# Linear attention layer followed by a top-two mixture of experts

A Trainium2 kernel in raw Bass, and a series of changes to it. Each change is traced through the code, then its result is given.

Token tiles are normalised and each token is routed to two experts; the tiles are processed as 16 pairs by an attention that multiplies feature matrices instead of scoring every token pair. PE does the matmuls and transposes into eight PSUM banks, ACT the exponentials, ReLU and rounded copies, DVE the reductions, masks and routing arithmetic, and Pool the constants and the indirect scatter of rows into `slots_x`. Thirteen pairs run first. Then 43 expert units, 28 of two tiles and 15 of one, pass through six rotating input buffers, and each operand of `up` is split into a high and a low part for three products. Every order between engines is a hand-placed semaphore count, and `settle` makes DVE wait for its own previous result.

## The inputs

The reference program's inputs, by name, type and shape:

~~~text
L0_attn_x: float32 [16, 256, 128]
L0_attn_w_qkv: float32 [128, 384]
L0_attn_w_out: float32 [128, 128]
L0_attn_b_out: float32 [128]
L0_attn_proj: float32 [16, 8, 32]
L0_ffn_router_w: float32 [8, 128]
L0_ffn_router_b: float32 [8]
L0_ffn_temperature: float32 [1]
L0_ffn_wg: float32 [8, 128, 256]
L0_ffn_wp: float32 [8, 128, 256]
L0_ffn_wo: float32 [8, 256, 128]
~~~

## The kernel

This version passes the check below. Parts that the changes do not touch are left out, as marked.

~~~python
from contextlib import ExitStack
import concourse.bass as bass
from concourse import mybir
F32 = mybir.dt.float32
F32R = mybir.dt.float32r
I32 = mybir.dt.int32
ALU = mybir.AluOpType
ACT = mybir.ActivationFunctionType
AX_X = mybir.AxisListType.X
P = 128
LN_EPS = 1e-5
DEN_EPS = 1e-6
GATE_EPS = 1e-8
SQRT_TABLE = "sqrt_and_others"
EXP_LN_TABLE = "natural_log_exp_and_others"
def build_program(nc, x, wqT, wkT, wv, w_out, b_out, proj, router_wT, router_b, temperature, w_expert, out):
    D = wv.shape[0]
    NT = x.shape[1] // D
    NB = NT // 2
    HEADS, F = 16, proj.shape[1]
    HD = D // HEADS
    E = router_wT.shape[1]
    FF = w_expert.shape[2] // 3
    FC = FF // P
    FEAT = HEADS * F
    CH = FEAT // P
    HC = HEADS // CH
    VC = HC * HD
    AUG = VC + HC
    TOPK = 2
    ST = 256
    SLOT_TILES = (NT * P * TOPK - E) // ST + E
    FULL = (NT * P * TOPK // P - E) // 2
    HALVES = (NT * P * TOPK + E * (P - 1)) // P - 2 * FULL
    UNITS = FULL + HALVES
    RETURNS = 2 * FULL + HALVES
    LOOP = 6
    GROUP = 4
    NG = NT // GROUP
    BY_ACT = 2
    EARLY = 13
    FLIGHT = 4
    SETTLED = 24
    YR = 16
    POOL_GROUPS = (1, 4)
    UP = 3
    CONSTS = 14
    DX = D + 16
    SPARE = SLOT_TILES * ST
    ROWS = SPARE + ST
    TOKENS = NT * P
    slots_x = nc.dram_tensor("slots_x", [ROWS, DX], F32, kind="Internal").ap()
    units = nc.dram_tensor("units", [UNITS, 2], I32, kind="Internal").ap()
    rows_y = nc.dram_tensor("rows_y", [SLOT_TILES * ST + TOPK * TOKENS, D], F32, kind="Internal").ap()
    with ExitStack() as ctx:
        def sb(name, shape, dt=F32):
            return ctx.enter_context(nc.sbuf_tensor(name, shape, dt))
        def sem(name):
            return ctx.enter_context(nc.semaphore(name))
        ident = sb("ident", [P, P])
        ones = sb("ones", [P, P])
        earlier = sb("earlier", [P, P])
        earlier_r, ones_r = sb("earlier_r", [P, P], F32R), sb("ones_r", [P, P], F32R)
        head_of_row = sb("head_of_row", [P, HEADS])
        chunk_mask = sb("chunk_mask", [P, AUG])
        choice_keep = sb("choice_keep", [P, NT, E])
        unit_lines = sb("unit_lines", [P, 2])
        scan_keep = sb("scan_keep", [P, E, NT])
        spare_row = sb("spare_row", [P, RETURNS])
        eps_tile = sb("eps_tile", [P, 1])
        acc = sb("acc", [P, NT, D])
        xn = sb("xn", [P, NT, DX])
# ... lines 73 to 93 left out
        qT_sb = [sb(f"qT_sb{h}", [P, CH * P]) for h in range(2)]
        den = sb("den", [P, 2 * CH, HC])
        inv_den = sb("inv_den", [P, 2 * CH, HC])
        att = sb("att", [P, 2 * P])
        attT = sb("attT", [P, 2 * P])
        W = NT * E
        scores = sb("scores", [P, W])
        row_max, row_sum, row_ln = (sb(n, [P, NT]) for n in ("row_max", "row_sum", "row_ln"))
        row_shift, row_exp, row_log = (sb(n, [P, W]) for n in ("row_shift", "row_exp", "row_log"))
        col_negmax, col_sum, col_share = (sb(n, [P, 1]) for n in ("col_negmax", "col_sum", "col_share"))
        col_exp, col_scaled = (sb(n, [P, 2 * P]) for n in ("col_exp", "col_scaled"))
        col_inv, row_inv = col_exp[:, 0:P], row_ln
        gate_exp = sb("gate_exp", [P, W])
        gate_sum, gate_inv = (sb(n, [P, NT]) for n in ("gate_sum", "gate_inv"))
        top = [sb(f"top{k}", [P, NT]) for k in range(TOPK)]
        chosen = [sb(f"chosen{k}", [P, W]) for k in range(TOPK)]
        how_many = sb("how_many", [P, W])
        mask = sb("mask", [P, W], F32R)
        top_sum, top_inv = sb("top_sum", [P, NT]), sb("top_inv", [P, NT])
        second_weight = sb("second_weight", [P, NT])
        prefix, start = (sb(n, [P, E, NT]) for n in ("prefix", "start"))
        position, picked = sb("position", [P, W]), [sb(f"picked{k}", [P, W]) for k in range(TOPK)]
        padded_i, whole_i = sb("padded_i", [P, E], I32), sb("whole_i", [P, E], I32)
# ... lines 117 to 138 left out
        bank = [ctx.enter_context(nc.psum_tensor(f"bank{i}", [P, 512], F32)) for i in range(8)]
        V_BANK, Z_BANK, QT_BANK, KV_BANK, ROUTE_BANK = 0, 1, 5, 6, 7
        XT_BANK, UP_BANK, Y_BANK = 0, 2, 6
        ND = CH * AUG
# ... lines 143 to 148 left out
        stats_done, moments_done, std_done, rstd_done, shift_done = (
            sem(n) for n in ("stats_done", "moments_done", "std_done", "rstd_done", "shift_done"))
        xn_by_pool, xn_by_act = sem("xn_by_pool"), sem("xn_by_act")
        xnT_ready, xnT_copied, scores_ready, base_added = (
            sem(n) for n in ("xnT_ready", "xnT_copied", "scores_ready", "base_added"))
        diag_ready, w_feat_ready, w_feat_copied = sem("diag_ready"), sem("w_feat_ready"), sem("w_feat_copied")
        w_feat_split, xnT_rounded, xnT_split = sem("w_feat_split"), sem("xnT_rounded"), sem("xnT_split")
        z_ready, z_negmax, z_shifted, feat_ready = (
            sem(n) for n in ("z_ready", "z_negmax", "z_shifted", "feat_ready"))
        v_ready, v_copied, ones_set, kv_ready, kv_masked = (
            sem(n) for n in ("v_ready", "v_copied", "ones_set", "kv_ready", "kv_masked"))
        qT_ready, qT_copied, nd_ready, den_step, att_ready = (
            sem(n) for n in ("qT_ready", "qT_copied", "nd_ready", "den_step", "att_ready"))
# ... lines 162 to 188 left out
        N_FEATURE_WEIGHTS, N_WEIGHTS = 3, 5
        def routing_tile(j):
            return (j % 2) * NB + j // 2
        def by_tile(t):
            return t[:, :].rearrange("p (i e) -> p i e", e=E)
        def by_expert(t):
            return t[:, :].rearrange("p (e i) -> p i e", e=E)
        def wide(t, n):
            return t[:, :].unsqueeze(2).broadcast_to([P, t.shape[1], n])
        def over_tiles(t, n):
            return t[:, :].unsqueeze(1).broadcast_to([P, n, t.shape[1]])
        def xnT(j):
            return v_aug[:, j, 0:P]
        def xnT_group(g):
            return v_aug[:, g * GROUP:(g + 1) * GROUP, 0:P]
        def v_group(g):
            return v_aug[:, g * GROUP:(g + 1) * GROUP, :].rearrange("p j (c a) -> p (j c) a", a=AUG)
        def by_token_tile(t):
            return t.rearrange("p (j d) -> p j d", d=P)
        def v_bank(g):
            return bank[(KV_BANK, V_BANK)[g % 2]]
        def qT_bank(h):
            return (QT_BANK, ROUTE_BANK)[h]
        def by_half(t):
            return t.rearrange("p (h c) -> p h c", h=2)
        def late(v, n):
            return not isinstance(v, int) or v >= n
        def attend_early(step):
            for b in range(EARLY):
                step(b, b // 2, b % 2, tail=b > 0)
# ... lines 219 to 224 left out
        def ahead(n, q, r):
            return LOOP * q + r + n, q + (r + n) // LOOP, (r + n) % LOOP
        def kv_bank(b):
            return bank[Z_BANK if isinstance(b, int) and b == NB - 1 else KV_BANK]
        def nd(b):
            return kv_bank(b)[:, ND:ND + 2 * CH * AUG].rearrange("p (c a) -> p c a", a=AUG)
        def xT_bank(r):
            return bank[XT_BANK + r % 2][:, 0:ST]
        def up_bank(half, r):
            return bank[UP_BANK + 2 * half + r % 2]
        def y_bank(r, t):
            return bank[Y_BANK + r % 2][:, t * D:(t + 1) * D]
# ... lines 237 to 245 left out
        DVE_GROUPS = tuple(g for g in range(NG) if g not in POOL_GROUPS)
# ... lines 247 to 255 left out
            tiles = acc[:, g * GROUP:(g + 1) * GROUP, :].rearrange("p j d -> p (j d)")
            engine.tensor_tensor(tiles, y_plane(k, g), tiles, ALU.add).then_inc(added, 1)
        def exists(k):
            return not isinstance(k, int) or k < UNITS
        def halves(k):
            return 2 if not isinstance(k, int) or k < FULL else 1
        def first_half(k):
            return 2 * k if k < FULL else FULL + k
        def by_chunk(t, k):
            return t.rearrange("p (c s) -> p c s", c=FC)[:, :, 0:halves(k) * P]
        def experts(engine, step):
            for k in range(LOOP):
                step(k // LOOP, k % LOOP)
# ... lines 269 to 276 left out
        def _(sp):
            for g in range(NG):
                cols = slice(g * GROUP * D, (g + 1) * GROUP * D)
                sp.dma_start(acc[:, g * GROUP:(g + 1) * GROUP, :].rearrange("p j d -> p (j d)"),
                             x[:, cols]).then_inc(x_landed[g], 16)
            for dst, src in ((wv_sb[:, :], wv), (w_out_sb[:, :], w_out), (b_out_sb[:, :], b_out.broadcast_to([P, D])),
                             (router_b_sb[:, :], router_b.broadcast_to([P, E])),
                             (temp_sb[:, :], temperature.broadcast_to([P, 1]))):
                sp.dma_start(dst, src).then_inc(weights_landed, 16)
            sp.wait_ge(zeros_set, 1)
            ZR = ROWS // P
            for r in range(0, ZR, 2):
# ... lines 289 to 307 left out
            def expert_step(q, r):
                weights, rows = ahead(LOOP - 1, q, r), ahead(LOOP - 1, q, r)
                if exists(weights[0]) and late(weights[0], LOOP):
                    read_unit(weights[0])
                    load_weights(*weights)
                    load_rows(*rows)
# ... lines 314 to 342 left out
        def _(pool):
            def row_after(k, first, end):
                pool.iota(xn[:, first:end, D], pattern=[[1, end - first]], base=SPARE + k * TOKENS + first,
                          channel_multiplier=NT, allow_small_or_imprecise_dtypes=True).then_inc(meta_set, 1)
            def second_choice(first, end, part):
                for i in range(FLIGHT):
                    pool.wait_ge(scattered[i], 16 * (end // FLIGHT))
                row_after(1, first, end)
                halves = slice(first // 2, end // 2)
                pool.tensor_copy(in_token_order(xn, D + 1)[:, :, halves], in_routing_order(second_weight)[:, :, halves])\
                    .then_inc(meta_set, 1)
                pool.wait_ge(meta_set, 3 + 2 * part)
            pool.memset(head_of_row[:, :], 1.0).then_inc(head_set, 1)
            pool.memset(eps_tile[:, :], LN_EPS).then_inc(consts_set, 1)
            pool.memset(ones[:, :], 1.0).then_inc(consts_set, 1)
            pool.wait_ge(head_set, 1)
            pool.affine_select(out=head_of_row[:, :], in_=head_of_row[:, :], compare_op=ALU.is_ge, fill=0.0, base=0,
                               pattern=[[-HD, HEADS]], channel_multiplier=1).then_inc(head_set, 1)
            pool.memset(zeros, 0.0).then_inc(zeros_set, 1)
            pool.wait_ge(head_set, 2)
            pool.affine_select(out=head_of_row[:, :], in_=head_of_row[:, :], compare_op=ALU.is_ge, fill=0.0,
                               base=HD - 1, pattern=[[HD, HEADS]], channel_multiplier=-1).then_inc(head_set, 1)
            pool.memset(ident[:, :], 0.0).then_inc(zeros_set, 1)
            pool.memset(xn[:, :, D:DX], 0.0).then_inc(zeros_set, 1)
            pool.memset(earlier[:, :], 1.0).then_inc(zeros_set, 1)
            pool.memset(scan_keep[:, :, :], 1.0).then_inc(zeros_set, 1)
            pool.memset(choice_keep[:, :, :], 1.0).then_inc(zeros_set, 1)
            pool.wait_ge(zeros_set, 6)
            pool.affine_select(out=ident[:, :], in_=ident[:, :], compare_op=ALU.not_equal, fill=1.0, base=0,
                               pattern=[[-1, P]], channel_multiplier=1).then_inc(ident_set, 1)
            pool.affine_select(out=earlier[:, :], in_=earlier[:, :], compare_op=ALU.is_ge, fill=0.0, base=-1,
                               pattern=[[1, P]], channel_multiplier=-1).then_inc(consts_set, 1)
            pool.wait_ge(consts_set, 3)
            pool.tensor_copy(earlier_r[:, :], earlier[:, :]).then_inc(consts_set, 1)
            pool.tensor_copy(ones_r[:, :], ones[:, :]).then_inc(consts_set, 1)
            row_after(0, 0, NT)
            pool.iota(spare_row[:, :], pattern=[[P, RETURNS]], base=0, channel_multiplier=1,
                      allow_small_or_imprecise_dtypes=True).then_inc(consts_set, 1)
            pool.memset(scan_keep[:, :, 0:1], 0.0).then_inc(consts_set, 1)
            pool.memset(choice_keep[:, :, 0:1], 0.0).then_inc(consts_set, 1)
            pool.iota(unit_lines[:, 0:1], pattern=[[0, 1]], base=0, channel_multiplier=ST,
                      allow_small_or_imprecise_dtypes=True).then_inc(consts_set, 1)
            pool.iota(unit_lines[:, 1:2], pattern=[[0, 1]], base=FULL * P, channel_multiplier=P,
                      allow_small_or_imprecise_dtypes=True).then_inc(consts_set, 1)
            pool.memset(shift_of_part[:, 2 * E:2 * E + 1], float(2 * ROWS)).then_inc(consts_set, 1)
            pool.memset(expert_step_of_part[:, :], 1.0).then_inc(consts_set, 1)
            pool.wait_ge(consts_set, CONSTS - 2)
            pool.memset(expert_step_of_part[:, E - 1:E], float(1 - E)).then_inc(consts_set, 1)
            pool.memset(expert_step_of_part[:, 2 * E - 1:2 * E], 0.0).then_inc(consts_set, 1)
            for g in range(NG):
                pool.wait_ge(rstd_done, g + 1)
# ... lines 394 to 398 left out
            for g in range(NG):
                cols = slice(g * GROUP * P, (g + 1) * GROUP * P)
                pool.wait_ge(xnT_copied, g + 1)
                pool.tensor_copy(by_token_tile(xnT_high[:, cols]), xnT_group(g)).then_inc(xnT_rounded, 1)
                pool.wait_ge(xnT_rounded, g + 1)
                pool.tensor_tensor(by_token_tile(xnT_low[:, cols]), xnT_group(g), by_token_tile(xnT_high[:, cols].bitcast(F32)),
# ... lines 405 to 410 left out
            def half_tile(n):
                return n // 2, slice(n % 2 * D // 2, (n % 2 + 1) * D // 2)
            def add_xn(n):
                j, cols = half_tile(n)
                pool.tensor_tensor(acc[:, j, cols], acc[:, j, cols], xn[:, j, cols], ALU.add).then_inc(base_added, 1)
            def add_bias(n):
                j, cols = half_tile((n + 4 * (EARLY - 1)) % (2 * NT))
                pool.tensor_tensor(acc[:, j, cols], acc[:, j, cols], b_out_sb[:, cols], ALU.add).then_inc(bias_added, 1)
            pool.wait_ge(weights_landed, 16 * N_WEIGHTS)
            pool.wait_ge(xn_by_pool, NG)
# ... lines 421 to 425 left out
            for n in range(3):
# ... lines 427 to 429 left out
                to = to[:, :].rearrange("p (i e) -> p i e", e=half)
                pool.tensor_tensor(to, parts[:, :, 0:half], parts[:, :, half:2 * half], ALU.add).then_inc(gates_summed, 1)
                parts = to
            pool.wait_ge(gates_summed, 3)
            pool.tensor_scalar(gate_sum[:, :], gate_sum[:, :], GATE_EPS, None, ALU.add).then_inc(gates_summed, 1)
            for g in range(NG - 2, NG):
                set_ones(g)
            pool.wait_ge(gates_inverted, 1)
            pool.wait_ge(meta_set, 1)
            for k in range(TOPK):
                pool.tensor_tensor(top[k][:, :], top[k][:, :], gate_inv[:, :], ALU.mult).then_inc(shares_step, 1)
            pool.wait_ge(shares_step, TOPK)
            pool.tensor_scalar(top_sum[:, :], top[0][:, :], GATE_EPS, None, ALU.add).then_inc(shares_step, 1)
            pool.wait_ge(shares_step, TOPK + 1)
            pool.tensor_tensor(top_sum[:, :], top_sum[:, :], top[1][:, :], ALU.add).then_inc(shares_step, 1)
            pool.wait_ge(top_inverted, 1)
            pool.tensor_tensor(in_token_order(xn, D + 1), in_routing_order(top[0]), in_routing_order(top_inv), ALU.mult)\
                .then_inc(weights_set, 1)
            pool.tensor_tensor(second_weight[:, :], top[1][:, :], top_inv[:, :], ALU.mult).then_inc(weights_set, 1)
            pool.wait_ge(zeros_landed, 16 * (ROWS // P // 2))
            pool.wait_ge(weights_set, TOPK)
            add_xn(0)
            for k in range(TOPK):
                pool.wait_ge(slots_ready, k + 1)
                for j in range(NT):
                    i = routing_tile(j)
                    n = k * NT + j
                    if k == 1 and j == 0:
                        second_choice(0, SETTLED, 0)
                    if k == 1 and j == SETTLED:
                        second_choice(SETTLED, NT, 1)
                    if n >= FLIGHT:
                        pool.wait_ge(scattered[n % FLIGHT], 16 * (n // FLIGHT))
                    if n >= 1:
                        add_xn(n)
                    pool.indirect_dma_start(slots_x, bass.IndirectOffsetOnAxis(slot_i[k][:, i:i + 1], 0),
                                            xn[:, j, :], None).then_inc(scattered[n % FLIGHT], 16)
            spent = [t[:, :] for t in (scores, row_shift, row_exp, row_log, col_exp, col_scaled, gate_exp, how_many, position,
                                       *picked, *chosen)] + [scan_keep[:, :, :].rearrange("p e i -> p (e i)")]
            def fill_gap(n):
                if n < 2 * NT:
                    add_bias(n)
                else:
                    pool.tensor_tensor(spent[n - 2 * NT][:, 0:D // 2], b_out_sb[:, 0:D // 2], b_out_sb[:, D // 2:D], ALU.add)
# ... lines 474 to 491 left out
        def _(pe):
            def feature_weights():
                pe.wait_ge(feature_weights_landed, 16 * N_FEATURE_WEIGHTS)
                pe.wait_ge(diag_ready, 1)
                diag = proj_diag[:, :, :].rearrange("p h f -> p (h f)")
                pe.matmul(bank[2][:, :], wkT_sb[:, :], diag, start=True, stop=True).then_inc(w_feat_ready, 1)
                pe.matmul(bank[3][:, :], wqT_sb[:, :], diag, start=True, stop=True).then_inc(w_feat_ready, 1)
            def keep_warm(n, free_bank):
                for _ in range(n):
                    pe.matmul(bank[free_bank][:, 0:P], ones[:, :], ones[:, :], start=True, stop=True)
# ... lines 502 to 528 left out
            def z(n, f):
                if n == 0:
                    pe.wait_ge(xnT_split, f // 2 + 1)
                if late(f, 1):
                    pe.wait_ge(z_shifted, 4 * f + n - 3)
                to, half, qk = bank[Z_BANK + n][:, :], n % 2, n // 2
                pe.matmul(to, xT(xnT_high, f, half), w_feat_high[:, qk, :], start=True, stop=False)
                pe.matmul(to, xT(xnT_high, f, half), w_feat_low[:, qk, :], start=False, stop=False)
                pe.matmul(to, xT(xnT_low, f, half), w_feat_high[:, qk, :], start=False, stop=True).then_inc(z_ready, 1)
# ... lines 538 to 545 left out
            def kv(b, par):
                pe.wait_ge(feat_ready, 4 * b + 2)
                pe.wait_ge(v_copied, NG - 1 if b == 0 else NG)
                pe.wait_ge(ones_set, b // 2 + 1)
                if isinstance(b, int) and b == NB - 1:
                    pe.wait_ge(z_shifted, 4 * b + 1)
                elif late(b, 1):
                    pe.wait_ge(att_ready, b)
                if isinstance(b, int) and b == EARLY:
                    pe.wait_ge(y_scaled, UNITS)
                for c in range(CH):
                    for h in range(2):
                        mm = pe.matmul(kv_bank(b)[:, c * AUG:(c + 1) * AUG], feat[par][h][:, c * P:(c + 1) * P],
                                       v_aug[:, 2 * b + h, c * AUG:(c + 1) * AUG], start=(h == 0), stop=(h == 1))
                mm.then_inc(kv_ready, 1)
            def qT(h, b, par):
                pe.wait_ge(feat_ready, 4 * b + 3 + h)
                if h == 1:
                    pe.wait_ge(positions_set, 1)
                    if late(b, 1):
                        pe.wait_ge(qT_copied, 2 * b)
                elif late(b, 2):
                    pe.wait_ge(acc_added, b - 1)
                for c in range(CH):
                    mm = pe.transpose(bank[qT_bank(h)][:, c * P:(c + 1) * P],
                                      feat[par][2 + h][:, c * P:(c + 1) * P], ident[:, :])
                mm.then_inc(qT_ready, 1)
            def numden(b, par):
                pe.wait_ge(qT_copied, 2 * b + 2)
                pe.wait_ge(kv_masked, b + 1)
                for h in range(2):
                    for c in range(CH):
                        at = ND + (h * CH + c) * AUG
                        mm = pe.matmul(kv_bank(b)[:, at:at + AUG], qT_sb[h][:, c * P:(c + 1) * P],
                                       kv_sb[par][:, c, :], start=True, stop=True)
                mm.then_inc(nd_ready, 1)
            def attention_T(b):
                pe.wait_ge(att_ready, b + 1)
                for h in range(2):
                    mm = pe.transpose(bank[V_BANK][:, (2 + h) * P:(3 + h) * P], att[:, h * P:(h + 1) * P],
                                      ident[:, :])
                mm.then_inc(attT_ready, 1)
            def project(b, last):
                pe.wait_ge(attT_copied, b + 1)
                pe.wait_ge(acc_added, NB - 1) if last else pe.wait_ge(qT_copied, 2 * b + 3)
                for h in range(2):
                    mm = pe.matmul(bank[QT_BANK][:, h * P:(h + 1) * P], attT[:, h * P:(h + 1) * P],
                                   w_out_sb[:, :], start=True, stop=True)
                mm.then_inc(proj_ready, 1)
# ... lines 595 to 611 left out
            def counts():
                pe.wait_ge(mask_ready, 1)
                pe.matmul(bank[ROUTE_BANK][:, 0:W], earlier_r[:, :], mask[:, :], start=True, stop=True)
                pe.matmul(bank[ROUTE_BANK][:, W:2 * W], ones_r[:, :], mask[:, :], start=True, stop=True)\
                    .then_inc(counts_ready, 1)
            def route():
                router(NG - 1)
                pe.wait_ge(w_feat_split, 2)
                z(0, 0)
                z(1, 0)
                values(0)
                values(1)
                rows_to_columns()
                z(2, 0)
                values(2)
                columns_to_rows()
                z(3, 0)
                values(3)
                column_totals(1)
                values(4)
                values(5)
                column_totals(2)
                values(6)
                values(7)
            def step(b, b_half, par, front=True, back=True, tail=True):
                f = b + 1
                if front:
                    z(0, f)
                    z(1, f)
                if back:
                    kv(b, par)
                if not front and back:
                    qT(0, b, par)
                    keep_warm(4, Z_BANK + 2)
                    qT(1, b, par)
                    attention_T(b - 1)
                    keep_warm(2, Z_BANK + 2)
                    numden(b, par)
                    project(b - 1, last=False)
                    keep_warm(6, Z_BANK + 1)
                    return
                if tail:
                    attention_T(b - 1)
                if back:
                    qT(0, b, par)
                whole = isinstance(b, int) and b == 0
                if whole:
                    pe.wait_ge(v_copied, NG)
                    keep_warm(7, V_BANK)
                    counts()
                if front:
                    z(2, f)
                if whole:
                    z(3, f)
                    keep_warm(8, V_BANK)
                if back:
                    qT(1, b, par)
                if isinstance(b, int) and b == 1:
                    pe.wait_ge(z_shifted, 4 * f)
                    keep_warm(6, Z_BANK + 3)
                last_z = isinstance(f, int) and f == NB - 1
                if front and not whole and not last_z:
                    z(3, f)
                if tail:
                    project(b - 1, last=not back)
                if whole:
                    keep_warm(3, V_BANK)
                if back:
                    numden(b, par)
                if last_z:
                    z(3, f)
            route()
            attend_early(step)
            def rows_T(k, q, r):
                pe.wait_ge(rows_landed[r], 16 * (q + 1))
                if late(k, 2):
                    pe.wait_ge(xT_low_ready, k - 1)
                for t in range(halves(k)):
                    mm = pe.transpose(xT_bank(r)[:, t * P:(t + 1) * P], x_tile[r][:, t, 0:D], ident[:, :])
                mm.then_inc(xT_ready, 1)
            def up(k, q, r):
                n = r % UP
                pe.wait_ge(xT_low_ready, k + 1)
                pe.wait_ge(w_low_ready, k + 1)
                if late(k, 2):
                    pe.wait_ge(hidden_ready, k - 1)
                for half in range(2):
                    for c in range(FC):
                        cols = slice(half * FF + c * P, half * FF + (c + 1) * P)
                        rows = slice(0, halves(k) * P)
                        to = up_bank(half, r)[:, c * ST:c * ST + halves(k) * P]
                        pe.matmul(to, w_high[n][:, cols], xT_high[n][:, rows], start=True, stop=False)
                        pe.matmul(to, w_high[n][:, cols], xT_low[n][:, rows], start=False, stop=False)
                        mm = pe.matmul(to, w_low[n][:, cols], xT_high[n][:, rows], start=False, stop=True)
                    mm.then_inc(up_ready, 1)
            def down(k, q, r):
                pe.wait_ge(hidden_ready, k + 1)
                if late(k, 2):
                    pe.wait_ge(y_scaled, k - 1)
                for t in range(halves(k)):
                    for c in range(FC):
                        at = 2 * FF + c * D
                        mm = pe.matmul(y_bank(r, t), hidden[r % UP][:, c, t * P:(t + 1) * P],
                                       w_tile[:, r, at:at + D], start=(c == 0), stop=(c == FC - 1))
                mm.then_inc(y_ready, 1)
            def expert_step(q, r):
                first = isinstance(q, int) and LOOP * q + r == 0
                if first:
                    down(*ahead(0, q, r))
                if exists(ahead(3, q, r)[0]):
                    rows_T(*ahead(3, q, r))
                if exists(ahead(2, q, r)[0]):
                    up(*ahead(2, q, r))
                if not first:
                    down(*ahead(0, q, r))
# ... lines 727 to 739 left out
        def _(act):
# ... lines 741 to 789 left out
            def route():
                act.wait_ge(row_shifted, 1)
                act.activation(row_exp[:, :], row_shift[:, :], ACT.Exp).then_inc(row_exped, 1)
                act.wait_ge(row_summed, 1)
                act.activation(row_ln[:, :], row_sum[:, :], ACT.Ln).then_inc(row_lned, 1)
                features(0, 0, 0)
                copy_values(0)
                act.wait_ge(col_maxed, 1)
                act.activation(col_exp[:, :], bank[ROUTE_BANK][:, 0:W], ACT.Exp, bias=col_negmax[:, :],
                               accum_out=col_sum[:, :]).then_inc(col_summed, 1)
                features(1, 0, 0)
                for g in range(1, 4):
                    copy_values(g)
                features(2, 0, 0)
                for g in range(4, NG):
                    copy_values(g)
                features(3, 0, 0)
            def step(b, b_half, par, front=True, back=True, tail=True):
                f, f_par = b + 1, 1 - par
                if tile_split_in(b) is not None:
# ... lines 810 to 825 left out
                    features(2, f, f_par)
                    features(3, f, f_par)
            def rows_high(k, q, r):
                act.wait_ge(xT_ready, k + 1)
                if late(k, UP):
                    act.wait_ge(up_ready, 2 * (k - UP + 1))
                act.copy(xT_high[r % UP][:, 0:halves(k) * P], xT_bank(r)[:, 0:halves(k) * P]).then_inc(xT_high_ready, 1)
            def weights_high(k, q, r):
                act.wait_ge(w_landed[r], 16 * (q + 1))
                act.copy(w_high[r % UP][:, :], w_tile[:, r, 0:2 * FF]).then_inc(w_high_ready, 1)
            def relu(k, q, r):
                act.wait_ge(up_ready, 2 * k + 1)
                if late(k, 2):
                    act.wait_ge(hidden_ready, k - 1)
                act.activation(by_chunk(gate_act[r % 2][:, :], k), by_chunk(up_bank(0, r)[:, :], k), ACT.Relu)\
                    .then_inc(relu_done, 1)
            def scale_y(k, q, r):
                act.wait_ge(y_ready, k + 1)
                if late(k, YR):
                    act.wait_ge(y_sent[k % YR], 2 * 16 * (k // YR))
                for t in range(halves(k)):
                    ins = act.mul(y_tile(k, t), y_bank(r, t), x_tile[r][:, t, D + 1:D + 2])
                ins.then_inc(y_scaled, 1)
            def expert_step(q, r):
                first = LOOP * q + r == 0
                if first:
                    scale_y(*ahead(0, q, r))
                if exists(ahead(3, q, r)[0]):
                    rows_high(*ahead(3, q, r))
                    weights_high(*ahead(3, q, r))
                if exists(ahead(2, q, r)[0]):
                    relu(*ahead(2, q, r))
                if not first:
                    scale_y(*ahead(0, q, r))
            route()
            attend_early(step)
# ... lines 862 to 872 left out
            for b in range(NB - 2, NB):
                act.wait_ge(added_by_dve, TOPK * (len(DVE_GROUPS) - 1) + 1 + b - (NB - 2) + 1)
                act.dma_start(out[:, 2 * b * D:2 * (b + 1) * D], acc[:, 2 * b:2 * b + 2, :].rearrange("p j d -> p (j d)"))\
                    .then_inc(out_stored, 16)
        @block.vector
        def _(dve):
# ... lines 879 to 921 left out
            def z_shift(n, f):
                dve.wait_ge(z_negmax, 4 * f + n + 1)
                if late(f, 1):
                    dve.wait_ge(feat_ready, 4 * f + n - 3)
                dve.tensor_tensor(z_sb[n][:, :].rearrange("p (h f) -> p h f", f=F), args(n), wide(neg_max[n], F),
                                  ALU.add).then_inc(z_shifted, 1)
            def mask_kv(b, par):
# ... lines 929 to 931 left out
                dve.tensor_tensor(kv_sb[par][:, :, :], kv_bank(b)[:, 0:CH * AUG].rearrange("p (c a) -> p c a", c=CH),
                                  over_tiles(chunk_mask, CH), ALU.mult).then_inc(kv_masked, 1)
            def denominators(b):
                dve.wait_ge(nd_ready, b + 1)
# ... lines 936 to 956 left out
            def settle(ins):
                own[0] += 1
                ins.then_inc(route_step, 1)
                dve.wait_ge(route_step, own[0])
            def choose(k, values):
                settle(dve.tensor_reduce(top[k][:, :], by_tile(values), AX_X, ALU.max))
                settle(dve.tensor_tensor(by_tile(is_best), by_tile(values), wide(top[k], E), ALU.is_equal))
                settle(dve.tensor_tensor_scan(how_many[:, :], choice_keep[:, :, :].rearrange("p i e -> p (i e)"), is_best,
                                              0.0, ALU.mult, ALU.add))
                settle(dve.scalar_tensor_tensor(chosen[k][:, :], how_many[:, :], 1.0, is_best, ALU.is_equal, ALU.mult))
            def row_shares(src, to, n):
                settle(dve.tensor_reduce(row_sum[:, :], src, AX_X, ALU.add))
                settle(dve.reciprocal(row_inv[:, :], row_sum[:, :]))
                dve.tensor_tensor(by_tile(to), src, wide(row_inv, E), ALU.mult).then_inc(rows_scaled, 1)
            def column_shares(to, n):
                dve.wait_ge(cols_totalled, n)
                dve.wait_ge(rows_scaled, n)
                settle(dve.reciprocal(col_inv, bank[ROUTE_BANK][:, (n - 1) * P:n * P]))
                return dve.tensor_tensor(by_half(to[:, :]), by_half(row_exp[:, :]), col_inv.unsqueeze(1).broadcast_to([P, 2, P]), ALU.mult)
            def route():
# ... lines 977 to 984 left out
                dve.wait_ge(row_exped, 1)
                dve.tensor_reduce(row_sum[:, :], by_tile(row_exp), AX_X, ALU.add).then_inc(row_summed, 1)
                z_shift(0, 0)
                dve.wait_ge(row_lned, 1)
# ... lines 989 to 997 left out
                settle(dve.reciprocal(col_share[:, :], col_sum[:, :]))
                dve.tensor_scalar(col_scaled[:, :], col_exp[:, :], col_share[:, :], None, ALU.mult).then_inc(col_normed, 1)
                z_max(2, 0)
                dve.wait_ge(rows_in, 1)
# ... lines 1002 to 1037 left out
            def pick_slots(k):
                settle(dve.tensor_tensor(picked[k][:, :], chosen[k][:, :], position[:, :], ALU.mult))
                settle(dve.tensor_reduce(slot_f[k][:, :], by_tile(picked[k]), AX_X, ALU.add))
                dve.tensor_copy(slot_i[k][:, :], slot_f[k][:, :]).then_inc(slots_ready, 1)
            def number_units(part_of_work):
                if part_of_work == 0:
                    settle(dve.tensor_scalar(half_i[:, :], padded_i[:, :], float(-P), None, ALU.add))
                    settle(dve.tensor_scalar(odd_i[:, :], half_i[:, :], P, None, ALU.bitwise_and))
                    settle(dve.tensor_copy(part[:, E:2 * E], odd_i[:, :]))
                elif part_of_work == 1:
                    settle(dve.scalar_tensor_tensor(part[:, 0:E], part[:, E:2 * E], -2.0, whole_i[:, :], ALU.mult, ALU.add))
                    settle(dve.scalar_tensor_tensor(part_start[:, E:2 * E], part[:, E:2 * E], -2.0, end_slot[:, :],
                                                    ALU.mult, ALU.add))
                    settle(dve.tensor_copy(part_start[:, 0:E], first_slot[:, :]))
                    settle(dve.tensor_tensor_scan(part_end[:, :], ones[:, 0:2 * E], part[:, :], 0.0, ALU.mult, ALU.add))
                elif part_of_work == 2:
                    settle(dve.tensor_tensor(part_from[:, :], part_end[:, :], part[:, :], ALU.subtract))
                    settle(dve.tensor_tensor(shift_of_part[:, 0:2 * E], part_start[:, :], part_from[:, :], ALU.subtract))
                    settle(dve.tensor_tensor(part_step[:, :], shift_of_part[:, 1:2 * E + 1], shift_of_part[:, 0:2 * E],
                                             ALU.subtract))
                    settle(dve.tensor_tensor(unit_at[:, :], unit_lines[:, 0:1], unit_lines[:, 1:2], ALU.min))
                elif part_of_work == 3:
                    settle(dve.scalar_tensor_tensor(part_past[:, :], part_end[:, :], unit_at[:, :], part_step[:, :],
                                                    ALU.is_le, ALU.mult))
                    settle(dve.tensor_reduce(unit_shift[:, :], part_past[:, :], AX_X, ALU.add))
                    settle(dve.scalar_tensor_tensor(part_past[:, :], part_end[:, :], unit_at[:, :], expert_step_of_part[:, :],
                                                    ALU.is_le, ALU.mult))
                elif part_of_work == 4:
                    settle(dve.tensor_reduce(unit_expert[:, :], part_past[:, :], AX_X, ALU.add))
                    settle(dve.tensor_tensor(unit_at[:, :], unit_at[:, :], unit_shift[:, :], ALU.add))
                    dve.tensor_scalar(unit_i[:, 0:1], unit_at[:, :], float(SPARE), 1.0 / P, ALU.min, ALU.mult)\
                        .then_inc(experts_ready, 1)
                    dve.tensor_copy(unit_i[:, 1:2], unit_expert[:, :]).then_inc(experts_ready, 1)
            def step(b, b_half, par, front=True, back=True, tail=True):
                f = b + 1
                divides = tail and not (isinstance(b, int) and b in (1, EARLY))
# ... lines 1074 to 1101 left out
                if tail:
                    add_projection(b - 1)
                if front:
                    z_shift(3, f)
                if isinstance(b, int) and b == 2:
                    pick_slots(1)
                if isinstance(b, int) and 3 <= b < 8:
                    number_units(b - 3)
            dve.wait_ge(chunk_mask_set, 1 + 2 * HC)
            dve.wait_ge(consts_set, CONSTS)
            dve.wait_ge(weights_landed, 16 * N_WEIGHTS)
            settle(dve.tensor_scalar(temp_lim[:, :], temp_sb[:, :], 0.1, None, ALU.max))
            settle(dve.reciprocal(inv_temp[:, :], temp_lim[:, :]))
            settle(dve.tensor_scalar(router_b_sb[:, :], router_b_sb[:, :], inv_temp[:, :], None, ALU.mult))
            def rows_low(k, q, r):
                dve.wait_ge(xT_high_ready, k + 1)
                cols = slice(0, halves(k) * P)
                dve.tensor_tensor(xT_low[r % UP][:, cols], xT_bank(r)[:, cols], xT_high[r % UP][:, cols].bitcast(F32),
                                  ALU.subtract).then_inc(xT_low_ready, 1)
            def multiply(k, q, r):
                dve.wait_ge(relu_done, k + 1)
                dve.wait_ge(up_ready, 2 * k + 2)
                if late(k, UP):
                    dve.wait_ge(y_ready, k - UP + 1)
                dve.tensor_tensor(hidden[r % UP][:, :, 0:halves(k) * P], by_chunk(up_bank(1, r)[:, :], k),
                                  by_chunk(gate_act[r % 2][:, :], k), ALU.mult).then_inc(hidden_ready, 1)
            def number_rows(k, q, r):
                mine = slice(first_half(k), first_half(k) + halves(k))
                dve.tensor_tensor(row_i[:, mine], x_tile[r][:, 0:halves(k), D], spare_row[:, mine], ALU.max)\
                    .then_inc(rows_numbered, 1)
            def weights_low(k, q, r):
                dve.wait_ge(w_high_ready, k + 1)
                if late(k, UP):
                    dve.wait_ge(up_ready, 2 * (k - UP + 1))
                dve.tensor_tensor(w_low[r % UP][:, :], w_tile[:, r, 0:2 * FF], w_high[r % UP][:, :].bitcast(F32),
                                  ALU.subtract).then_inc(w_low_ready, 1)
            def expert_step(q, r):
                if exists(ahead(3, q, r)[0]):
                    rows_low(*ahead(3, q, r))
                    weights_low(*ahead(3, q, r))
                    number_rows(*ahead(3, q, r))
                if exists(ahead(2, q, r)[0]):
                    multiply(*ahead(2, q, r))
            route()
            attend_early(step)
            denominators(EARLY - 1)
# ... lines 1148 to 1164 left out
            add_projection(NB - 1)
            dve.wait_ge(acc_added, NB)
            for n in range(len(DVE_GROUPS) - 1):
                combine_group(n)
# ... lines 1169 to 1175 left out
def kernel(L0_attn_x, L0_attn_w_qkv, L0_attn_w_out, L0_attn_b_out, L0_attn_proj, L0_ffn_router_w, L0_ffn_router_b,
# ... lines 1177 to 1181 left out
    B, T, D = x.shape
    NT = B * T // P
    w_qkv = np.asarray(L0_attn_w_qkv)
    wg, wp, wo = (np.asarray(a) for a in (L0_ffn_wg, L0_ffn_wp, L0_ffn_wo))
    E, _, FF = wg.shape
# ... lines 1187 to 1202 left out
    args = [nc.dram_tensor(n, a.shape, mybir.dt.from_np(a.dtype), kind="ExternalInput").ap() for n, a in arrays.items()]
    out = nc.dram_tensor("out_dram", (P, NT * D), F32, kind="ExternalOutput").ap()
# ... lines 1205 to 1209 left out
~~~

## The check

Each version is built for the chip and then run in the instruction-level simulator with its race detector on. The run must end, and the outputs must be finite and agree with the reference within bounds. A version can fail by a data race (a PSUM bank conflict among them), a semaphore race, a deadlock, NaN or inf, wrong values, a read of memory that it has not written, or a refusal by the build. The simulator fills memory that was never written with NaN and refuses most reads of bytes that still belong to an earlier tile.

## Change 1, to the kernel above

This one passes the check and is taken as given; a later change starts from it.

~~~diff
--- before.py
+++ after.py
@@ -1062,8 +1062,8 @@
                     settle(dve.tensor_reduce(unit_shift[:, :], part_past[:, :], AX_X, ALU.add))
                     settle(dve.scalar_tensor_tensor(part_past[:, :], part_end[:, :], unit_at[:, :], expert_step_of_part[:, :],
                                                     ALU.is_le, ALU.mult))
-                elif part_of_work == 4:
                     settle(dve.tensor_reduce(unit_expert[:, :], part_past[:, :], AX_X, ALU.add))
+                elif part_of_work == 5:
                     settle(dve.tensor_tensor(unit_at[:, :], unit_at[:, :], unit_shift[:, :], ALU.add))
                     dve.tensor_scalar(unit_i[:, 0:1], unit_at[:, :], float(SPARE), 1.0 / P, ALU.min, ALU.mult)\
                         .then_inc(experts_ready, 1)
@@ -1105,8 +1105,8 @@
                     z_shift(3, f)
                 if isinstance(b, int) and b == 2:
                     pick_slots(1)
-                if isinstance(b, int) and 3 <= b < 8:
-                    number_units(b - 3)
+                if isinstance(b, int) and b in (1, 3, 4, 5, 6, 7):
+                    number_units((1, 3, 4, 5, 6, 7).index(b))
             dve.wait_ge(chunk_mask_set, 1 + 2 * HC)
             dve.wait_ge(consts_set, CONSTS)
             dve.wait_ge(weights_landed, 16 * N_WEIGHTS)
~~~

## Change 2, to the kernel above

~~~diff
--- before.py
+++ after.py
@@ -1049,16 +1049,17 @@
                     settle(dve.scalar_tensor_tensor(part_start[:, E:2 * E], part[:, E:2 * E], -2.0, end_slot[:, :],
                                                     ALU.mult, ALU.add))
                     settle(dve.tensor_copy(part_start[:, 0:E], first_slot[:, :]))
+                elif part_of_work == 2:
                     settle(dve.tensor_tensor_scan(part_end[:, :], ones[:, 0:2 * E], part[:, :], 0.0, ALU.mult, ALU.add))
-                elif part_of_work == 2:
                     settle(dve.tensor_tensor(part_from[:, :], part_end[:, :], part[:, :], ALU.subtract))
                     settle(dve.tensor_tensor(shift_of_part[:, 0:2 * E], part_start[:, :], part_from[:, :], ALU.subtract))
+                elif part_of_work == 3:
                     settle(dve.tensor_tensor(part_step[:, :], shift_of_part[:, 1:2 * E + 1], shift_of_part[:, 0:2 * E],
                                              ALU.subtract))
                     settle(dve.tensor_tensor(unit_at[:, :], unit_lines[:, 0:1], unit_lines[:, 1:2], ALU.min))
-                elif part_of_work == 3:
                     settle(dve.scalar_tensor_tensor(part_past[:, :], part_end[:, :], unit_at[:, :], part_step[:, :],
                                                     ALU.is_le, ALU.mult))
+                elif part_of_work == 4:
                     settle(dve.tensor_reduce(unit_shift[:, :], part_past[:, :], AX_X, ALU.add))
                     settle(dve.scalar_tensor_tensor(part_past[:, :], part_end[:, :], unit_at[:, :], expert_step_of_part[:, :],
                                                     ALU.is_le, ALU.mult))
~~~

The change moves the branch boundaries inside number_units, so that parts 2, 3 and 4 begin at different instructions, and leaves the calls in step alone. Two things are to be checked: whether each buffer, from part_end to part_past, is still written before the instruction that reads it, and whether every branch of number_units, including the one that increments experts_ready, is reached by a call.

`step` calls `number_units(b - 3)` for b from 3 to 7, so with 0, 1, 2, 3 and 4, once each. In the new text part 2 opens with the scan into `part_end`, which `part_from` reads next. Part 3 writes `part_step`, `unit_at` and the first `part_past`. Part 4 reduces that into `unit_shift` and writes the second `part_past`. Each instruction goes through `settle`, so every buffer named here is written before it is read.

The new `elif part_of_work == 4:` stands above the old `elif part_of_work == 4:`, which the diff keeps. The chain takes the first match, so the old body is never emitted: no `unit_expert`, no `unit_i`, and neither `.then_inc(experts_ready, 1)`.

`experts_ready` stays at 0 where 2 increments were due. SP needs the finished unit table before it can load a unit, so `w_landed[0]` stays at 0. `weights_high(0)` on ACT waits for 16 there, `weights_low(0)` on DVE for `w_high_ready` 1, and PE, which needs results of both in every pair, stops with them. DVE holds no instruction that could raise `experts_ready`, so the engines stop for good.

Verdict: it deadlocks.

Result: the version deadlocked.

~~~text
DeadlockException: Deadlock detected!
simulate(): machine quiescent with 8 timeline(s) still parked — deadlock:
  The program has branches, so an instruction said to be still to come may never run.
  Core 0: SP is stuck at I-108 (DMACopy, kernel.py:316): experts_ready (Sem173) is 0 and must be >= 2. Nothing found on this core adds to it.
  Core 0: PE is stuck at I-2524 (EventSemaphore, just before kernel.py:592): attT_copied (Sem149) is 8 and must be >= 9. ACT I-4108 (TensorCopy, kernel.py:789) would add 1, but comes 8 instructions after I-4096, where ACT is stuck; 7 more instructions would add to it.
  Core 0: ACT is stuck at I-4096 (TensorCopy, kernel.py:835): w_landed0 (Sem178) is 0 and must be >= 16. SP I-119 (DMACopy, kernel.py:306) would add 16, but comes 4 instructions after I-108, where SP is stuck; 6 more instructions would add to it.
[cut]
~~~

## Change 3, on top of change 1

~~~diff
--- before.py
+++ after.py
@@ -63,7 +63,7 @@
         earlier_r, ones_r = sb("earlier_r", [P, P], F32R), sb("ones_r", [P, P], F32R)
         head_of_row = sb("head_of_row", [P, HEADS])
         chunk_mask = sb("chunk_mask", [P, AUG])
-        choice_keep = sb("choice_keep", [P, NT, E])
+        rank_of_expert = sb("rank_of_expert", [P, E])
         unit_lines = sb("unit_lines", [P, 2])
         scan_keep = sb("scan_keep", [P, E, NT])
         spare_row = sb("spare_row", [P, RETURNS])
@@ -104,10 +104,10 @@
         col_exp, col_scaled = (sb(n, [P, 2 * P]) for n in ("col_exp", "col_scaled"))
         col_inv, row_inv = col_exp[:, 0:P], row_ln
         gate_exp = sb("gate_exp", [P, W])
-        gate_sum, gate_inv = (sb(n, [P, NT]) for n in ("gate_sum", "gate_inv"))
+        gate_sum, gate_inv, best_rank = (sb(n, [P, NT]) for n in ("gate_sum", "gate_inv", "best_rank"))
         top = [sb(f"top{k}", [P, NT]) for k in range(TOPK)]
         chosen = [sb(f"chosen{k}", [P, W]) for k in range(TOPK)]
-        how_many = sb("how_many", [P, W])
+        ranked = sb("ranked", [P, W])
         mask = sb("mask", [P, W], F32R)
         top_sum, top_inv = sb("top_sum", [P, NT]), sb("top_inv", [P, NT])
         second_weight = sb("second_weight", [P, NT])
@@ -366,8 +366,7 @@
             pool.memset(xn[:, :, D:DX], 0.0).then_inc(zeros_set, 1)
             pool.memset(earlier[:, :], 1.0).then_inc(zeros_set, 1)
             pool.memset(scan_keep[:, :, :], 1.0).then_inc(zeros_set, 1)
-            pool.memset(choice_keep[:, :, :], 1.0).then_inc(zeros_set, 1)
-            pool.wait_ge(zeros_set, 6)
+            pool.wait_ge(zeros_set, 5)
             pool.affine_select(out=ident[:, :], in_=ident[:, :], compare_op=ALU.not_equal, fill=1.0, base=0,
                                pattern=[[-1, P]], channel_multiplier=1).then_inc(ident_set, 1)
             pool.affine_select(out=earlier[:, :], in_=earlier[:, :], compare_op=ALU.is_ge, fill=0.0, base=-1,
@@ -379,7 +378,8 @@
             pool.iota(spare_row[:, :], pattern=[[P, RETURNS]], base=0, channel_multiplier=1,
                       allow_small_or_imprecise_dtypes=True).then_inc(consts_set, 1)
             pool.memset(scan_keep[:, :, 0:1], 0.0).then_inc(consts_set, 1)
-            pool.memset(choice_keep[:, :, 0:1], 0.0).then_inc(consts_set, 1)
+            pool.iota(rank_of_expert[:, :], pattern=[[-1, E]], base=E, channel_multiplier=0,
+                      allow_small_or_imprecise_dtypes=True).then_inc(consts_set, 1)
             pool.iota(unit_lines[:, 0:1], pattern=[[0, 1]], base=0, channel_multiplier=ST,
                       allow_small_or_imprecise_dtypes=True).then_inc(consts_set, 1)
             pool.iota(unit_lines[:, 1:2], pattern=[[0, 1]], base=FULL * P, channel_multiplier=P,
@@ -448,7 +448,6 @@
             pool.tensor_tensor(second_weight[:, :], top[1][:, :], top_inv[:, :], ALU.mult).then_inc(weights_set, 1)
             pool.wait_ge(zeros_landed, 16 * (ROWS // P // 2))
             pool.wait_ge(weights_set, TOPK)
-            add_xn(0)
             for k in range(TOPK):
                 pool.wait_ge(slots_ready, k + 1)
                 for j in range(NT):
@@ -460,11 +459,10 @@
                         second_choice(SETTLED, NT, 1)
                     if n >= FLIGHT:
                         pool.wait_ge(scattered[n % FLIGHT], 16 * (n // FLIGHT))
-                    if n >= 1:
-                        add_xn(n)
+                    add_xn(n)
                     pool.indirect_dma_start(slots_x, bass.IndirectOffsetOnAxis(slot_i[k][:, i:i + 1], 0),
                                             xn[:, j, :], None).then_inc(scattered[n % FLIGHT], 16)
-            spent = [t[:, :] for t in (scores, row_shift, row_exp, row_log, col_exp, col_scaled, gate_exp, how_many, position,
+            spent = [t[:, :] for t in (scores, row_shift, row_exp, row_log, col_exp, col_scaled, gate_exp, ranked, position,
                                        *picked, *chosen)] + [scan_keep[:, :, :].rearrange("p e i -> p (e i)")]
             def fill_gap(n):
                 if n < 2 * NT:
@@ -642,10 +640,9 @@
                     kv(b, par)
                 if not front and back:
                     qT(0, b, par)
-                    keep_warm(4, Z_BANK + 2)
                     qT(1, b, par)
+                    keep_warm(6, Z_BANK + 1)
                     attention_T(b - 1)
-                    keep_warm(2, Z_BANK + 2)
                     numden(b, par)
                     project(b - 1, last=False)
                     keep_warm(6, Z_BANK + 1)
@@ -657,7 +654,7 @@
                 whole = isinstance(b, int) and b == 0
                 if whole:
                     pe.wait_ge(v_copied, NG)
-                    keep_warm(7, V_BANK)
+                    keep_warm(9, V_BANK)
                     counts()
                 if front:
                     z(2, f)
@@ -669,17 +666,12 @@
                 if isinstance(b, int) and b == 1:
                     pe.wait_ge(z_shifted, 4 * f)
                     keep_warm(6, Z_BANK + 3)
-                last_z = isinstance(f, int) and f == NB - 1
-                if front and not whole and not last_z:
+                if front and not whole:
                     z(3, f)
                 if tail:
                     project(b - 1, last=not back)
-                if whole:
-                    keep_warm(3, V_BANK)
                 if back:
                     numden(b, par)
-                if last_z:
-                    z(3, f)
             route()
             attend_early(step)
             def rows_T(k, q, r):
@@ -961,9 +953,9 @@
             def choose(k, values):
                 settle(dve.tensor_reduce(top[k][:, :], by_tile(values), AX_X, ALU.max))
                 settle(dve.tensor_tensor(by_tile(is_best), by_tile(values), wide(top[k], E), ALU.is_equal))
-                settle(dve.tensor_tensor_scan(how_many[:, :], choice_keep[:, :, :].rearrange("p i e -> p (i e)"), is_best,
-                                              0.0, ALU.mult, ALU.add))
-                settle(dve.scalar_tensor_tensor(chosen[k][:, :], how_many[:, :], 1.0, is_best, ALU.is_equal, ALU.mult))
+                settle(dve.tensor_tensor(by_tile(ranked), by_tile(is_best), over_tiles(rank_of_expert, NT), ALU.mult))
+                settle(dve.tensor_reduce(best_rank[:, :], by_tile(ranked), AX_X, ALU.max))
+                settle(dve.tensor_tensor(by_tile(chosen[k]), by_tile(ranked), wide(best_rank, E), ALU.is_equal))
             def row_shares(src, to, n):
                 settle(dve.tensor_reduce(row_sum[:, :], src, AX_X, ALU.add))
                 settle(dve.reciprocal(row_inv[:, :], row_sum[:, :]))
~~~

The change replaces the scan in choose with a product by rank_of_expert, a maximum and a comparison, adjusts Pool's constants and first add_xn, and rearranges PE's keep_warm and last z(3, f). Two things are to be checked: whether chosen[k] marks exactly one expert per token, the first on a tie, and whether each moved PE write enters a bank whose earlier readers have been waited for.

Pool's iota gives `rank_of_expert` the values E down to 1, alike on every partition. It replaces one memset among the 14 `consts_set` increments, and DVE waits for `CONSTS` = 14 before `route()`. `is_best` is 1 at each maximum and 0 elsewhere, and at least one entry is 1, so `best_rank` is at least 1 and no zero of `ranked` equals it. The ranks differ, so exactly one expert matches, the first on a tie. `settle` separates all five steps. `add_xn(0)` now stands behind `slots_ready` 1, where `add_xn(1)`, the other half of tile 0, already stood.

`values(7)` gives NG 8, NT 32, NB 16. `keep_warm(9, V_BANK)` follows `pe.wait_ge(v_copied, NG)`, after all eight copies. `z(3, 15)` waits for `z_shifted` 60, so `z_shift(3, 14)` has read bank 4.

`keep_warm(6, Z_BANK + 1)` follows `qT(1, 15)`, which waits for `feat_ready` 64. The second of that pair's features consumes `z_sb[1]`, which `z_shift(1, 15)` wrote from bank 2. Expert readers of bank 2 ended before `kv(13)` passed `y_scaled` 43. The Trainium skill's TensorE page has matmuls start in program order, so each write follows its wait.

Verdict: it passes the check.

Result: the version passed the check.

## Change 4, on top of change 3

~~~diff
--- before.py
+++ after.py
@@ -97,11 +97,13 @@
         att = sb("att", [P, 2 * P])
         attT = sb("attT", [P, 2 * P])
         W = NT * E
-        scores = sb("scores", [P, W])
+        scores_shift, exp_log, cols = (sb(n, [P, 2 * W]) for n in ("scores_shift", "exp_log", "cols"))
+        scores, row_shift = scores_shift[:, 0:W], scores_shift[:, W:2 * W]
+        row_exp, row_log = exp_log[:, 0:W], exp_log[:, W:2 * W]
+        col_exp, col_scaled = cols[:, 0:W], cols[:, W:2 * W]
+        z_kept = [proj_diag[:, :, :].rearrange("p h f -> p (h f)"), scores_shift[:, :], exp_log[:, :], cols[:, :]]
         row_max, row_sum, row_ln = (sb(n, [P, NT]) for n in ("row_max", "row_sum", "row_ln"))
-        row_shift, row_exp, row_log = (sb(n, [P, W]) for n in ("row_shift", "row_exp", "row_log"))
         col_negmax, col_sum, col_share = (sb(n, [P, 1]) for n in ("col_negmax", "col_sum", "col_share"))
-        col_exp, col_scaled = (sb(n, [P, 2 * P]) for n in ("col_exp", "col_scaled"))
         col_inv, row_inv = col_exp[:, 0:P], row_ln
         gate_exp = sb("gate_exp", [P, W])
         gate_sum, gate_inv, best_rank = (sb(n, [P, NT]) for n in ("gate_sum", "gate_inv", "best_rank"))
@@ -152,6 +154,7 @@
         xnT_ready, xnT_copied, scores_ready, base_added = (
             sem(n) for n in ("xnT_ready", "xnT_copied", "scores_ready", "base_added"))
         diag_ready, w_feat_ready, w_feat_copied = sem("diag_ready"), sem("w_feat_ready"), sem("w_feat_copied")
+        kept_z_ready, kept_z_copied = sem("kept_z_ready"), sem("kept_z_copied")
         w_feat_split, xnT_rounded, xnT_split = sem("w_feat_split"), sem("xnT_rounded"), sem("xnT_split")
         z_ready, z_negmax, z_shifted, feat_ready = (
             sem(n) for n in ("z_ready", "z_negmax", "z_shifted", "feat_ready"))
@@ -1041,16 +1044,17 @@
                     settle(dve.scalar_tensor_tensor(part_start[:, E:2 * E], part[:, E:2 * E], -2.0, end_slot[:, :],
                                                     ALU.mult, ALU.add))
                     settle(dve.tensor_copy(part_start[:, 0:E], first_slot[:, :]))
+                elif part_of_work == 2:
                     settle(dve.tensor_tensor_scan(part_end[:, :], ones[:, 0:2 * E], part[:, :], 0.0, ALU.mult, ALU.add))
-                elif part_of_work == 2:
                     settle(dve.tensor_tensor(part_from[:, :], part_end[:, :], part[:, :], ALU.subtract))
                     settle(dve.tensor_tensor(shift_of_part[:, 0:2 * E], part_start[:, :], part_from[:, :], ALU.subtract))
+                elif part_of_work == 3:
                     settle(dve.tensor_tensor(part_step[:, :], shift_of_part[:, 1:2 * E + 1], shift_of_part[:, 0:2 * E],
                                              ALU.subtract))
                     settle(dve.tensor_tensor(unit_at[:, :], unit_lines[:, 0:1], unit_lines[:, 1:2], ALU.min))
-                elif part_of_work == 3:
                     settle(dve.scalar_tensor_tensor(part_past[:, :], part_end[:, :], unit_at[:, :], part_step[:, :],
                                                     ALU.is_le, ALU.mult))
+                elif part_of_work == 4:
                     settle(dve.tensor_reduce(unit_shift[:, :], part_past[:, :], AX_X, ALU.add))
                     settle(dve.scalar_tensor_tensor(part_past[:, :], part_end[:, :], unit_at[:, :], expert_step_of_part[:, :],
                                                     ALU.is_le, ALU.mult))
~~~

The change turns six routing buffers into halves of scores_shift, exp_log and cols, adds z_kept and two semaphores without users in the diff, and redistributes number_units over parts 2 to 4. Two things are to be checked: whether each view has the width and indexing that its users expect, without overlapping another, and whether every value of part_of_work selects one branch, with all instructions kept in order.

ACT's Exp reads `bank[ROUTE_BANK][:, 0:W]` into all of `col_exp`, which was `2 * P` wide, so W is 256 and all six buffers had 256 columns. Each new tensor has 512 columns and is cut into `0:W` and `W:2 * W`, which share none. A slice is an access pattern that can be sliced and rearranged again: `by_tile(row_exp)`, `by_half(row_exp[:, :])`, `col_exp[:, 0:P]` in `col_inv` and `t[:, :]` in `spent` see the same 256 or 128 columns. Dim 0 still steps one row of its tensor, as the Trainium skill's SBUF page requires. `z_kept` only names views, and nothing in the diff writes through it or uses the two semaphores.

The calls at b = 1, 3, 4, 5, 6 and 7 pass 0 to 5. Part 2 now holds the scan, `part_from` and `shift_of_part`; part 3 `part_step`, `unit_at` and the first `part_past`; part 4 `unit_shift`, the second `part_past` and `unit_expert`, up to `elif part_of_work == 5:`. Each value has one branch, the instructions keep their sequence through `settle`, and part 5 raises `experts_ready` twice.

Verdict: it passes the check.

Result: the version passed the check.
